# Phase-table work moved from GpSimd to VectorE, and the token-mixing pipeline re-buffered with separate coefficient tiles

A Trainium2 kernel in raw Bass, reviewed for correctness before it was run.

## The reference

~~~python
import numpy as np
import jax
import jax.numpy as jnp
def _softmax(x, axis=-1):
    return jax.nn.softmax(x, axis=axis)
def _gelu(x):
    return jax.nn.gelu(x, approximate=True)
def _silu(x):
    return jax.nn.silu(x)
def _sigmoid(x):
    return jax.nn.sigmoid(x)
def _layernorm(x, axis=-1, eps=1e-05):
    m = jnp.mean(x, axis=axis, keepdims=True)
    v = jnp.var(x, axis=axis, keepdims=True)
    return (x - m) / jnp.sqrt(v + eps)
def _scatter_add(tgt, idx, src, axis=0):
    return tgt.at[idx].add(src)
def _segment_sum(src, seg, n):
    return jax.ops.segment_sum(src, seg, n)
kernel_name = 'mk_vit_tower_d1_tok_img2048_r4_e84625'
def setup_inputs(seed: int=0):
    np.random.seed(seed)
    _w = jnp.asarray
    def _rec_inputs():
        import jax
        import jax.numpy as jnp
        _rk = jax.random.key(seed)
        x = -0.00178296 + 0.498989 * jax.random.normal(jax.random.fold_in(_rk, 1), (32, 256, 64, 2), jnp.float32)
        return x
    x = _rec_inputs()
    def _L0_tok_setup():
        import jax, jax.numpy as jnp
        import numpy as np
        H, N, CCH, LLEN = (256, 64, 1, 512)
        key = jax.random.key(seed)
        k1, k2 = jax.random.split(key, 2)
        log_dt = jax.random.uniform(k1, (H,), jnp.float32, float(np.log(0.001)), float(np.log(0.1)))
        C = 0.5 * jax.random.normal(k2, (CCH, H, N, 2), jnp.float32)
        log_w_real = jnp.full((H, N), float(np.log(0.5)), jnp.float32)
        w_imag = jnp.broadcast_to(np.pi * jnp.arange(N, dtype=jnp.float32), (H, N)) + jnp.zeros((H, N), jnp.float32)
        return {'C': C, 'log_dt': log_dt, 'log_w_real': log_w_real, 'w_imag': w_imag, 'L': LLEN}
    _L0_tok_all = _L0_tok_setup()
    _L0_tok_in = {k: v for k, v in _L0_tok_all.items() if k in ('log_dt', 'log_w_real', 'w_imag')}
    del _L0_tok_all
    def _L0_attn_setup():
        import jax, jax.numpy as jnp
        import numpy as np
        key = jax.random.key(seed)
        B, C, N = (8, 64, 512)
        x = jax.random.normal(key, (B, C, N), dtype=jnp.float32)
        return {'x': x}
    _L0_attn_all = _L0_attn_setup()
    _L0_attn_in = {k: v for k, v in _L0_attn_all.items() if k in ()}
    del _L0_attn_all
    def _L0_ffn_setup():
        import jax, jax.numpy as jnp
        import numpy as np
        B, S, D, E, FF, TOPK = (4, 512, 512, 8, 128, 2)
        key = jax.random.key(seed)
        k0, k1, k2, k3, k4 = jax.random.split(key, 5)
        x = jax.random.normal(k0, (B, S, D), dtype=jnp.float32)
        router_w = jax.random.normal(k1, (E, D), dtype=jnp.float32) * 0.02
        w1 = jax.random.normal(k2, (E, D, FF), dtype=jnp.float32) * 0.02
        w2 = jax.random.normal(k3, (E, FF, D), dtype=jnp.float32) * 0.02
        w3 = jax.random.normal(k4, (E, D, FF), dtype=jnp.float32) * 0.02
        return {'x': x, 'router_w': router_w, 'w1': w1, 'w2': w2, 'w3': w3}
    _L0_ffn_all = _L0_ffn_setup()
    _L0_ffn_in = {k: v for k, v in _L0_ffn_all.items() if k in ('router_w', 'w1', 'w2', 'w3')}
    del _L0_ffn_all
    return {'x': x, 'L0_tok_log_dt': _L0_tok_in['log_dt'], 'L0_tok_log_w_real': _L0_tok_in['log_w_real'], 'L0_tok_w_imag': _L0_tok_in['w_imag'], 'L0_ffn_router_w': _L0_ffn_in['router_w'], 'L0_ffn_w1': _L0_ffn_in['w1'], 'L0_ffn_w2': _L0_ffn_in['w2'], 'L0_ffn_w3': _L0_ffn_in['w3']}
def reference(x, L0_tok_log_dt, L0_tok_log_w_real, L0_tok_w_imag, L0_ffn_router_w, L0_ffn_w1, L0_ffn_w2, L0_ffn_w3):
    import jax
    import jax.numpy as jnp
    def _L0_tok_ref(C, log_dt, log_w_real, w_imag, L):
        import jax, jax.numpy as jnp
        import numpy as np
        H, N, CCH, LLEN = (256, 64, 1, 512)
        dt = jnp.exp(log_dt)
        Cc = C[..., 0] + 1j * C[..., 1]
        w = -jnp.exp(log_w_real) + 1j * w_imag
        dtA = w * dt[:, None]
        K = dtA[:, :, None] * jnp.arange(L)
        Cm = Cc * (jnp.exp(dtA) - 1.0) / w
        K = jnp.einsum('chn,hnl->chl', Cm, jnp.exp(K))
        return 2 * K.real
    def _L0_attn_ref(x):
        import jax, jax.numpy as jnp
        import numpy as np
        scores = jnp.einsum('bci,bcj->bij', x, x)
        weights = jax.nn.softmax(scores, axis=-1)
        context = jnp.einsum('bij,bcj->bci', weights, x)
        return context
    def _L0_ffn_ref(x, router_w, w1, w2, w3):
        import jax, jax.numpy as jnp
        import numpy as np
        B, S, D, E, FF, TOPK = (4, 512, 512, 8, 128, 2)
        bsz, seq, dim = x.shape
        num_experts = router_w.shape[0]
        x_flat = x.reshape(-1, dim)
        expert_scores = x_flat @ router_w.T
        top_scores, selected = jax.lax.top_k(expert_scores, TOPK)
        top_scores = jax.nn.softmax(top_scores.astype(jnp.float32), axis=-1).astype(x.dtype)
        flat_expert_idx = selected.reshape(-1)
        num_tokens_per_expert = jnp.bincount(flat_expert_idx, length=num_experts)
        sorted_indices = jnp.argsort(flat_expert_idx, stable=True)
        scatter_indices = sorted_indices // TOPK
        x_gathered = x_flat[scatter_indices]
        scores_sorted = top_scores.reshape(-1)[sorted_indices]
        xb = x_gathered.astype(jnp.bfloat16)
        gs = num_tokens_per_expert.astype(jnp.int32)
        w1b = w1.astype(jnp.bfloat16)
        w2b = w2.astype(jnp.bfloat16)
        w3b = w3.astype(jnp.bfloat16)
        x1 = jax.lax.ragged_dot(xb, w1b, gs)
        x3 = jax.lax.ragged_dot(xb, w3b, gs)
        h = jax.nn.silu(x1) * x3
        routed = jax.lax.ragged_dot(h, w2b, gs).astype(x.dtype)
        weighted = routed * scores_sorted[:, None]
        out_flat = jnp.zeros_like(x_flat).at[scatter_indices].add(weighted)
        return out_flat.reshape(bsz, seq, dim)
    h = _L0_tok_ref(x, L0_tok_log_dt, L0_tok_log_w_real, L0_tok_w_imag, 512)
    h = h + _L0_attn_ref(_layernorm(h, axis=-1))
    h = h + _L0_ffn_ref(_layernorm(h, axis=-1), L0_ffn_router_w, L0_ffn_w1, L0_ffn_w2, L0_ffn_w3)
    return h
_drawn_inputs = setup_inputs
def setup_inputs(seed=0):
    import zlib
    import numpy as np
    out = dict(_drawn_inputs(seed))
    spreads = {'L0_tok_log_w_real': (-0.6931471824645996, 0.2)}
    factors = {'L0_ffn_router_w': 3.686, 'L0_ffn_w1': 3.312, 'L0_ffn_w2': 3.242, 'L0_ffn_w3': 3.251}
    for name, (base, spread) in spreads.items():
        noise = np.random.default_rng([zlib.crc32(name.encode()), seed]).standard_normal(out[name].shape)
        drawn = base * np.exp(spread * noise) if base else spread * noise
        out[name] = jnp.asarray(drawn.astype(out[name].dtype))
    for name, factor in factors.items():
        out[name] = (out[name] * factor).astype(out[name].dtype)
    return out
~~~

## The kernel before

This version passed the check below.

Parts that the change does not touch are left out, as marked.

~~~python
import math
import concourse.bass as bass
from concourse import mybir
from contextlib import ExitStack
F32 = mybir.dt.float32
BF16 = mybir.dt.bfloat16
F16 = mybir.dt.float16
I32 = mybir.dt.int32
U32 = mybir.dt.uint32
ALU = mybir.AluOpType
ACT = mybir.ActivationFunctionType
AX_X = mybir.AxisListType.X
P = 128
FINE = 128
FINE_LO = 16
EPS = 1e-5
DMA = 16
TURN = 6.2831850
HALF_TURN = 3.1415925
ROUND = 12582912.0
LOG2E = 1.0 / math.log(2.0)
TWO_PI = 2.0 * math.pi
LN2_PARTS = (0.693359375, math.log(2.0) - 0.693359375)
TWO_PI_PARTS = (6.28125, 1.9340515136718750e-3, TWO_PI - 6.28125 - 1.9340515136718750e-3)
TAYLOR = [1.0 / math.factorial(k) for k in range(7, 0, -1)]
HALVINGS = 6
EXPM1_LOW = -32.0
GROUP = 8
class Chain:
    def __init__(self, engine, semaphore, start=0):
        self.engine, self.semaphore, self.start, self.count = engine, semaphore, start, 0
    def step(self, instruction, held=None):
# ... lines 33 to 35 left out
        if held is not None:
            self.engine.sem_inc(held, 1)
def transpose(nc, out, in_, ident, start=True, stop=True):
    return nc.tensor.matmul(out, in_, ident, is_transpose=True, start=start, stop=stop, skip_group_check=True)
def build_tables(nc, D, T, sem):
    H = D["log_dt"].shape[0]
    N = D["w_imag"].shape[0]
    M = T["coarse_a"].shape[1] + 1
    POWERS = [a0 for a0 in range(FINE_LO)] + [FINE_LO * a1 for a1 in range(FINE // FINE_LO)] \
        + [FINE * m for m in range(1, M)]
    HI0 = FINE_LO
    CO0 = HI0 + FINE // FINE_LO
    ALL = len(POWERS)
    inputs_here = sem("inputs_here")
    consts_set = sem("consts_set")
    pool_chain = sem("pool_chain")
    v_chain = sem("v_chain")
    turns_known = sem("turns_known")
    re_ready = sem("re_ready")
    angle_ready = sem("angle_ready")
    decay_ready = sem("decay_ready")
    lo_turns = sem("lo_turns")
    hi_turns = sem("hi_turns")
    sines_ready = sem("sines_ready")
    waves_ready = sem("waves_ready")
    abs_ready = sem("abs_ready")
    hi_scaled = sem("hi_scaled")
    with nc.Block() as block:
        @block.sync
        def _(sp):
            sp.dma_start(T["logs"][:, 0:H],
                         D["log_dt"].rearrange("(a h) -> a h", a=1).to_broadcast([P, H])).then_inc(inputs_here, DMA)
            for half in range(2):
                rows = slice(half * N, (half + 1) * N)
                sp.dma_start(T["w_imag"][rows, :], D["w_imag"][:, :]).then_inc(inputs_here, DMA)
                sp.dma_start(T["decay"][rows, :], D["log_w_real"][:, :]).then_inc(inputs_here, DMA)
            sp.dma_start(T["router_t"][:], D["router_t"].rearrange("(k p) e -> p k e", p=P)).then_inc(inputs_here, DMA)
        @block.gpsimd
        def _(pool):
            G = nc.gpsimd
            chain = Chain(pool, pool_chain)
            chain.step(G.memset(T["ident"][:], 0.0))
            chain.step(G.affine_select(out=T["ident"][:], in_=T["ident"][:], compare_op=ALU.not_equal, fill=1.0,
                                       base=0, pattern=[[-1, P]], channel_multiplier=1))
            chain.step(G.iota(T["ids_int"][:], pattern=[[1, T["expert_ids"].shape[1]]], base=0, channel_multiplier=0))
            G.tensor_copy(T["ident_b"][:], T["ident"][:]).then_inc(consts_set, 1)
            G.tensor_copy(T["ident16"][:], T["ident"][:]).then_inc(consts_set, 1)
            pool.wait_ge(inputs_here, 6 * DMA)
            rest = T["router_t"][:]
            for part in range(3):
                now = T["router_parts"][:, :, part, :]
                chain.step(G.tensor_copy(now, rest))
                if part < 2:
                    chain.step(G.tensor_tensor(rest, rest, now, ALU.subtract))
            G.tensor_copy(T["expert_ids"][:], T["ids_int"][:]).then_inc(consts_set, 1)
            G.memset(T["minus_half"][:], -0.5).then_inc(consts_set, 1)
            G.memset(T["quarter"][:], 0.5 * HALF_TURN).then_inc(consts_set, 1)
            pool.wait_ge(turns_known, 1)
            hi = slice(HI0, ALL)
            for i in range(HI0, ALL):
                G.tensor_scalar(T["frac"][:, i, :], T["turns"][:], float(POWERS[i]), None, ALU.mult)
                last = G.tensor_scalar(T["whole"][:, i, :], T["turns"][:], float(POWERS[i]), ROUND, ALU.mult, ALU.add)
            chain.step(last)
            chain.step(G.tensor_scalar(T["whole"][:, hi, :], T["whole"][:, hi, :], ROUND, None, ALU.subtract))
            G.tensor_tensor(T["frac"][:, hi, :], T["frac"][:, hi, :], T["whole"][:, hi, :], ALU.subtract)\
                .then_inc(hi_turns, 1)
            pool.wait_ge(waves_ready, 1)
            hi = slice(HI0, CO0)
            G.tensor_tensor(T["cosine"][:, hi, :], T["cosine"][:, hi, :], T["size"][:, hi, :], ALU.mult)
            G.tensor_tensor(T["frac"][:, hi, :], T["frac"][:, hi, :], T["size"][:, hi, :], ALU.mult).then_inc(hi_scaled, 1)
            co = slice(CO0, ALL)
            G.tensor_tensor(T["coarse_a"][:], T["cosine"][:, co, :], T["size"][:, co, :], ALU.mult)
            G.tensor_tensor(T["coarse_b"][:], T["frac"][:, co, :], T["size"][:, co, :], ALU.mult).then_inc(consts_set, 1)
            pool.wait_ge(consts_set, 6)
            G.tensor_scalar(T["coarse_b"][0:N, :, :], T["coarse_b"][0:N, :, :], -1.0, None, ALU.mult)
            pool.wait_ge(waves_ready, 2)
            G.tensor_tensor(T["lo_cos"][:], T["cosine"][:, 0:FINE_LO, :], T["size"][:, 0:FINE_LO, :], ALU.mult)\
                .then_inc(consts_set, 1)
        @block.vector
        def _(dve):
            V = nc.vector
            step = Chain(dve, v_chain).step
            def horner(q, r):
                step(V.tensor_scalar(q, r, TAYLOR[0], None, ALU.mult))
                for c in TAYLOR[1:]:
                    step(V.scalar_tensor_tensor(out=q, in0=q, scalar=c, in1=r, op0=ALU.add, op1=ALU.mult))
            dve.wait_ge(inputs_here, 6 * DMA)
            x, k, r, dt, ki = (T[n][:] for n in ("logs", "k", "r", "dt", "ki"))
            step(V.tensor_scalar(k, x, LOG2E, ROUND, ALU.mult, ALU.add))
            step(V.tensor_scalar(k, k, ROUND, -126.0, ALU.subtract, ALU.max))
            step(V.tensor_scalar(k, k, 127.0, None, ALU.min))
            step(V.scalar_tensor_tensor(out=r, in0=k, scalar=-LN2_PARTS[0], in1=x, op0=ALU.mult, op1=ALU.add))
            step(V.scalar_tensor_tensor(out=r, in0=k, scalar=-LN2_PARTS[1], in1=r, op0=ALU.mult, op1=ALU.add))
            horner(dt, r)
            step(V.tensor_scalar(ki, k, 127.0, None, ALU.add))
            step(V.tensor_scalar(ki, ki, 23, None, ALU.logical_shift_left))
            step(V.scalar_tensor_tensor(out=dt, in0=dt, scalar=1.0, in1=ki.bitcast(F32), op0=ALU.add, op1=ALU.mult))
            re, im, wi, decay, rad, turns = (T[n][:] for n in ("re", "im", "w_imag", "decay", "rad", "turns"))
            step(V.tensor_tensor(im, wi, dt, ALU.mult))
            step(V.tensor_scalar(k, im, 1.0 / TWO_PI, ROUND, ALU.mult, ALU.add))
            step(V.tensor_scalar(k, k, ROUND, None, ALU.subtract))
            step(V.scalar_tensor_tensor(out=rad, in0=k, scalar=-TWO_PI_PARTS[0], in1=im, op0=ALU.mult, op1=ALU.add))
            for part in TWO_PI_PARTS[1:]:
                step(V.scalar_tensor_tensor(out=rad, in0=k, scalar=-part, in1=rad, op0=ALU.mult, op1=ALU.add))
            step(V.tensor_scalar(turns, rad, 1.0 / TWO_PI, None, ALU.mult))
            V.sem_inc(turns_known, 1)
            dve.wait_ge(decay_ready, 1)
            step(V.scalar_tensor_tensor(out=re, in0=decay, scalar=-1.0, in1=dt, op0=ALU.mult, op1=ALU.mult))
            V.sem_inc(re_ready, 1)
            step(V.tensor_scalar(rad, rad, HALF_TURN, -HALF_TURN, ALU.min, ALU.max))
            V.sem_inc(angle_ready, 1)
            for i in range(HI0):
                last = V.tensor_scalar(T["whole"][:, i, :], turns, float(POWERS[i]), ROUND, ALU.mult, ALU.add)
            step(last)
            step(V.tensor_scalar(T["whole"][:, 0:HI0, :], T["whole"][:, 0:HI0, :], ROUND, None, ALU.subtract))
            for i in range(HI0):
                last = V.scalar_tensor_tensor(out=T["frac"][:, i, :], in0=turns, scalar=float(POWERS[i]),
                                              in1=T["whole"][:, i, :], op0=ALU.mult, op1=ALU.subtract)
            last.then_inc(lo_turns, 1)
            y, e = T["y"][:], T["e"][:]
            step(V.tensor_scalar(y, re, EXPM1_LOW, 0.5 ** HALVINGS, ALU.max, ALU.mult))
            horner(e, y)
            for _ in range(HALVINGS):
                step(V.scalar_tensor_tensor(out=e, in0=e, scalar=2.0, in1=e, op0=ALU.add, op1=ALU.mult))
            dve.wait_ge(sines_ready, 1)
            s, sh, er, ei = (T[n][:] for n in ("s", "sh", "er", "ei"))
            step(V.tensor_tensor(sh, sh, sh, ALU.mult))
            step(V.scalar_tensor_tensor(out=er, in0=e, scalar=1.0, in1=sh, op0=ALU.add, op1=ALU.mult))
            step(V.scalar_tensor_tensor(out=er, in0=er, scalar=-2.0, in1=e, op0=ALU.mult, op1=ALU.add))
            step(V.scalar_tensor_tensor(out=ei, in0=e, scalar=1.0, in1=s, op0=ALU.add, op1=ALU.mult))
            d, t, gr, gi = (T[n][:] for n in ("d", "t", "gr", "gi"))
            step(V.tensor_tensor(d, decay, decay, ALU.mult))
            step(V.tensor_tensor(t, wi, wi, ALU.mult))
            step(V.tensor_tensor(d, d, t, ALU.add))
            step(V.reciprocal(d, d))
            step(V.tensor_tensor(gr, ei, wi, ALU.mult))
            step(V.tensor_tensor(t, er, decay, ALU.mult))
            step(V.tensor_tensor(gr, gr, t, ALU.subtract))
            step(V.tensor_tensor(gi, ei, decay, ALU.mult))
            step(V.tensor_tensor(t, er, wi, ALU.mult))
            step(V.tensor_tensor(gi, gi, t, ALU.add))
            lo, hi = slice(0, N), slice(N, P)
            vr, vi = T["vr"], T["vi"]
            step(V.scalar_tensor_tensor(out=vr[lo, :], in0=gr[lo, :], scalar=2.0, in1=d[lo, :], op0=ALU.mult, op1=ALU.mult))
            step(V.scalar_tensor_tensor(out=vi[lo, :], in0=gi[lo, :], scalar=-2.0, in1=d[lo, :], op0=ALU.mult, op1=ALU.mult))
            step(V.scalar_tensor_tensor(out=vr[hi, :], in0=gi[hi, :], scalar=2.0, in1=d[hi, :], op0=ALU.mult, op1=ALU.mult))
            step(V.scalar_tensor_tensor(out=vi[hi, :], in0=gr[hi, :], scalar=2.0, in1=d[hi, :], op0=ALU.mult, op1=ALU.mult))
            dve.wait_ge(waves_ready, 2)
            step(V.tensor_tensor(T["lo_sin"][:], T["frac"][:, 0:HI0, :], T["size"][:, 0:HI0, :], ALU.mult))
            dve.wait_ge(hi_scaled, 1)
            a, b, u = T["hi_a"][:], T["hi_b"][:], T["size"][:, HI0:CO0, :]
# ... lines 187 to 193 left out
            step(V.tensor_tensor(u, si, vrb, ALU.mult))
            step(V.scalar_tensor_tensor(out=b, in0=b, scalar=-1.0, in1=u, op0=ALU.mult, op1=ALU.subtract))
        @block.scalar
        def _(act):
            S = nc.scalar
            act.wait_ge(inputs_here, 6 * DMA)
            S.activation(T["decay"][:], T["decay"][:], ACT.Exp).then_inc(decay_ready, 1)
            act.wait_ge(re_ready, 1)
            for i in range(ALL):
                S.activation(T["size"][:, i, :], T["re"][:], ACT.Exp, scale=float(POWERS[i]))
            act.wait_ge(angle_ready, 1)
            S.activation(T["s"][:], T["rad"][:], ACT.Sin)
            S.activation(T["sh"][:], T["rad"][:], ACT.Sin, scale=0.5).then_inc(sines_ready, 1)
            act.wait_ge(consts_set, 5)
            for n, (turns, part) in enumerate(((hi_turns, slice(HI0, ALL)), (lo_turns, slice(0, HI0)))):
                act.wait_ge(turns, 1)
                S.activation(T["cosine"][:, part, :], T["frac"][:, part, :], ACT.Abs).then_inc(abs_ready, 1)
                act.wait_ge(abs_ready, n + 1)
                S.activation(T["frac"][:, part, :], T["frac"][:, part, :], ACT.Sin, scale=TURN)
                S.activation(T["cosine"][:, part, :], T["cosine"][:, part, :], ACT.Sin, scale=-TURN,
                             bias=T["quarter"][:, 0:1]).then_inc(waves_ready, 1)
def mix_tokens(nc, D, T, W, PS, sem):
    H = D["log_dt"].shape[0]
    N = D["w_imag"].shape[0]
    M = T["coarse_a"].shape[1] + 1
    B = D["c"].shape[3]
    GROUPS = H // GROUP
    HALF = GROUP // 2
    A1 = FINE // FINE_LO
    c_here = [sem(f"c_here{p}") for p in range(2)]
    q_part_ready = sem("q_part_ready")
    p_part_ready = sem("p_part_ready")
    q_first = sem("q_first")
    p_first = sem("p_first")
    q_ready = sem("q_ready")
    p_ready = sem("p_ready")
    products_ready = sem("products_ready")
    products_stored = sem("products_stored")
    def c_count(g, p):
        return (g - p) * 2 * DMA + 4 * DMA
    def fine(table, q):
        return T[table][:, :, bass.ds(q * HALF, HALF)].rearrange("p a h -> p h a")
    def low(table, q):
        return fine(table, q).unsqueeze(2).to_broadcast([P, HALF, A1, FINE_LO])
    def high(table, q):
        return fine(table, q).unsqueeze(3).to_broadcast([P, HALF, A1, FINE_LO])
    def coarse(table, g):
        return T[table][:, :, bass.ds(g * GROUP, GROUP)].unsqueeze(3).to_broadcast([P, M - 1, GROUP, B])
    def over_steps(c):
        return c.unsqueeze(1).to_broadcast([P, M - 1, GROUP, B])
    with nc.Block() as block:
        @block.sync
        def _(sp):
            def load(g, p):
                for half in range(2):
                    rows = slice(half * N, (half + 1) * N)
                    for to, part in ((W["p"][p][rows, 0, :, :], half), (W["swapped"][p][rows, :, :], 1 - half)):
                        sp.dma_start(to, D["c"][part, :, bass.ds(g * GROUP, GROUP), :]).then_inc(c_here[p], DMA)
            load(0, 0)
            load(1, 1)
            with sp.Fori(1, GROUPS // 2) as i:
                for p in range(2):
                    sp.wait_ge(products_ready, 2 * (2 * i + p - 1))
                    load(2 * i + p, p)
        @block.gpsimd
        def _(pool):
            G = nc.gpsimd
            def group(g, p, first):
                pool.wait_ge(c_here[p], c_count(g, p))
                if not first:
                    pool.wait_ge(p_ready, g - 1)
                G.tensor_tensor(W["p_part"][p][:], coarse("coarse_b", g), over_steps(W["swapped"][p][:]), ALU.mult)\
                    .then_inc(p_part_ready, 1)
                for s in range(2):
                    q = 2 * g + s
                    if not first or p:
                        pool.wait_ge(q_ready, q - 1)
                    G.tensor_tensor(W["q_part"][s][:], high("hi_b", q), low("lo_sin", q), ALU.mult)\
                        .then_inc(q_part_ready, 1)
            group(0, 0, True)
            group(1, 1, True)
            with pool.Fori(1, GROUPS // 2) as i:
                for p in range(2):
                    group(2 * i + p, p, False)
        @block.scalar
        def _(act):
            S = nc.scalar
            with act.Fori(0, GROUPS // 2) as i:
                for n in range(4):
                    q = 4 * i + n
                    act.wait_ge(products_ready, q + 1)
                    S.activation(T["h_t"][:, :, :, bass.ds(q * HALF, HALF)].rearrange("a b m h -> a h m b"),
                                 PS[n][:].rearrange("a (h m b) -> a h m b", h=HALF, m=M), ACT.Copy)\
                        .then_inc(products_stored, 1)
        @block.vector
        def _(dve):
            V = nc.vector
            def group(g, p, first):
                def q_start(s):
                    q = 2 * g + s
                    if not first or p:
                        dve.wait_ge(products_ready, q - 1)
                    V.tensor_tensor(W["q"][s][:], high("hi_a", q), low("lo_cos", q), ALU.mult).then_inc(q_first, 1)
                def q_end(s):
                    q = 2 * g + s
                    dve.wait_ge(q_part_ready, q + 1)
                    dve.wait_ge(q_first, q + 1)
                    V.tensor_tensor(W["q"][s][:], W["q"][s][:], W["q_part"][s][:], ALU.add).then_inc(q_ready, 1)
                dve.wait_ge(c_here[p], c_count(g, p))
                V.tensor_tensor(W["p"][p][:, 1:M, :, :], coarse("coarse_a", g), over_steps(W["p"][p][:, 0, :, :]), ALU.mult)\
                    .then_inc(p_first, 1)
                q_start(0)
                dve.wait_ge(p_part_ready, g + 1)
                dve.wait_ge(p_first, g + 1)
                V.tensor_tensor(W["p"][p][:, 1:M, :, :], W["p"][p][:, 1:M, :, :], W["p_part"][p][:], ALU.add)\
                    .then_inc(p_ready, 1)
                q_end(0)
                q_start(1)
                q_end(1)
            group(0, 0, True)
            group(1, 1, True)
            with dve.Fori(1, GROUPS // 2) as i:
                for p in range(2):
                    group(2 * i + p, p, False)
        @block.tensor
        def _(pe):
            def group(g, p, first):
                pe.wait_ge(p_ready, g + 1)
                for s in range(2):
                    q = 2 * g + s
                    pe.wait_ge(q_ready, q + 1)
                    if not first:
                        pe.wait_ge(products_stored, q - 3)
                    for h in range(HALF):
                        last = nc.tensor.matmul(PS[2 * p + s][:, h * P:(h + 1) * P],
                                                W["q"][s][:, h, :, :].rearrange("p a1 a0 -> p (a1 a0)"),
                                                W["p"][p][:, :, s * HALF + h, :], start=True, stop=True)
                    last.then_inc(products_ready, 1)
            group(0, 0, True)
            group(1, 1, True)
            with pe.Fori(1, GROUPS // 2) as i:
                for p in range(2):
                    group(2 * i + p, p, False)
def tower(nc, D, T, W, PS, sem, out):
    B = D["c"].shape[3]
    E = D["w1"].shape[0]
    L = D["w1"].shape[1]
    M = L // FINE
    HC = D["log_dt"].shape[0] // P
    LC = L // P
    HALF = E // 2
    A, F, G_BANK, O_BANK = PS[0:2], PS[2:6], PS[6], PS[7]
    turned16 = PS[6][:].bitcast(F16)
    turned_b = PS[6][:].bitcast(BF16)
    weights_here = sem("weights_here")
    h_here = sem("h_here")
# ... lines 350 to 406 left out
    with nc.Block() as block:
        @block.sync
        def _(sp):
            def step(t, u, v, a):
                if a is not None:
                    sp.wait_ge(x_turned, HC * a)
                    sp.dma_start(W["h"][:], T["h_t"][:, bass.ds(a, 1), :, :].rearrange("a o m h -> a (o m) h"))\
                        .then_inc(h_here, DMA)
                for b, c in ((v, 1), (u, 0)):
                    if b is not None:
                        sp.wait_ge(result_ready, HC * b + c + 1)
                        sp.dma_start(out[bass.ds(b, 1), c * P:(c + 1) * P, :].rearrange("o p l -> (o p) l"),
                                     row(b, c)).then_inc(stored, DMA)
            run(sp, step)
            sp.wait_ge(stored, DMA * HC * B)
        @block.gpsimd
        def _(pool):
            G = nc.gpsimd
            for e in range(E):
                for w, name in enumerate(("w1", "w3")):
                    pool.dma_start(W["up"][:, :, e // HALF, w, (e % HALF) * P:(e % HALF + 1) * P],
                                   D[name][e, :, :].rearrange("(k p) f -> p k f", p=P)).then_inc(weights_here, DMA)
            pool.dma_start(W["down"][:], D["w2"].rearrange("e f d -> f e d")).then_inc(weights_here, DMA)
            def step(t, u, v, a):
                def norm(b, n, c):
                    count = norms(b, n, c)
                    scale = W["scale"][:, n, c:c + 1]
                    pool.wait_ge(moments_ready, count)
                    pool.sem_inc(pool_held, 1)
                    G.tensor_scalar(scale, W["moments"][:, n, c, 1:2], EPS, None, ALU.add).then_inc(scale_ready, 1)
                    pool.wait_ge(scale_ready, 2 * count - 1)
                    G.tensor_tensor(scale, scale, T["minus_half"][:], ALU.pow).then_inc(scale_ready, 1)
                    pool.wait_ge(scale_ready, 2 * count)
                    pool.sem_inc(pool_held, 1)
                    G.tensor_scalar(W["shift"][:, n, c:c + 1], W["moments"][:, n, c, 0:1], -1.0, scale,
                                    ALU.mult, ALU.mult).then_inc(norm_ready, 1)
                if a is not None:
                    for c in range(HC):
                        norm(a, 0, c)
                    for c in range(HC):
                        pool.wait_ge(x_hi_ready, HC * a + c + 1)
                        G.tensor_tensor(W["x_lo"][:, c, :], W["whole"][:, c, :], W["x_hi"][:, c, :], ALU.subtract)\
                            .then_inc(x_lo_ready, 1)
                if t is not None:
                    for c in range(HC):
                        norm(t, 1, c)
                    for c in range(HC):
                        pool.wait_ge(y_hi_ready, HC * t + c + 1)
                        G.tensor_tensor(W["y_lo"][:, c, :], W["whole"][:, c, :], W["y_hi"][:, c, :], ALU.subtract)\
                            .then_inc(y_lo_ready, 1)
            run(pool, step)
        @block.tensor
        def _(pe):
            mm = nc.tensor.matmul
            ident, ident16, ident_b = T["ident"][:], T["ident16"][:], T["ident_b"][:]
            def step(t, u, v, a):
# ... lines 463 to 485 left out
                def turn_h(c):
                    if c == 0:
                        pe.wait_ge(h_here, DMA * (a + 1))
                    if t is not None:
                        pe.wait_ge(p_lo_ready, LC * t + c + 3)
# ... lines 491 to 494 left out
                def context(c):
# ... lines 496 to 504 left out
                    last.then_inc(context_ready, 1)
                def turn_x(part, n, ready, turned):
                    pe.wait_ge(ready, HC * a + HC)
                    if t is not None:
# ... lines 509 to 527 left out
                def router(c):
# ... lines 529 to 537 left out
                    if c == HC - 1:
                        last.then_inc(router_ready, 1)
                def up(c, half):
                    if isinstance(u, int) and u == 0:
                        pe.wait_ge(weights_here, DMA * (2 * E + 1))
                        if c == 1:
                            pe.wait_ge(hidden_ready, half + 1)
                    else:
                        pe.wait_ge(hidden_ready, 4 * u + 2 * c + half - 1)
                    for w in range(2):
                        for k in range(LC):
# ... lines 549 to 617 left out
        def _(act):
            S = nc.scalar
            def step(t, u, v, a):
                def exp(i):
                    act.wait_ge(max_ready, LC * t + i + 1)
                    S.activation(W["probs"][:, i, :], A[min(i, 1)][:], ACT.Exp, bias=W["neg_max"][:, i:i + 1],
                                 accum_out=W["row_sum"][:, i:i + 1]).then_inc(exp_ready, 1)
                def copy_yt():
                    act.wait_ge(y_turned, HC * u + 2)
                    S.activation(W["yt"][:, 1, :, :, :], turned16.rearrange("l (n k t) -> l n k t", n=2, k=LC), ACT.Copy)\
                        .then_inc(yt_act, 1)
                def probs_hi(i):
                    act.wait_ge(probs_turned, LC * t + i + 1)
                    S.activation(W["p_hi"][:, :, i * P:(i + 1) * P],
                                 A[i // 3][:].rearrange("j (k i) -> j k i", k=LC), ACT.Copy).then_inc(p_hi_ready, 1)
                def silu(c, half):
                    act.wait_ge(up_ready, 4 * u + 2 * c + half + 1)
                    S.activation(W["silu"][:, half, :], F[2 * half][:], ACT.Silu).then_inc(silu_ready, 1)
                def keep_h(c):
                    act.wait_ge(moments_ready, norms(a, 0, c))
                    S.activation(row(a, c), A[c][:], ACT.Copy)
                def normalise(n, b, c, source, hi, ready):
                    act.wait_ge(norm_ready, norms(b, n, c))
                    for to in ("whole", hi):
                        last = S.activation(W[to][:, c, :], source, ACT.Identity, bias=W["shift"][:, n, c:c + 1],
# ... lines 643 to 652 left out
                if u is not None:
                    act.wait_ge(gap_ready, u + 1)
                    S.activation(W["gap_exp"][:], W["gap"][:], ACT.Exp).then_inc(gap_exp_ready, 1)
                if t is not None:
# ... lines 657 to 678 left out
                if a is not None:
                    act.wait_ge(x_lo_turned, a + 1)
                    S.activation(W["xt_lo"][:], A[1][:].bitcast(F16).rearrange("j (c k n) -> j c k n", c=HC, k=LC),
                                 ACT.Copy).then_inc(xt_lo_ready, 1)
                if t is not None:
                    normalise(1, t, 1, row(t, 1), "y_hi", y_hi_ready)
            run(act, step)
        @block.vector
        def _(dve):
            V = nc.vector
            GATE_STEPS = 8
            def step(t, u, v, a):
# ... lines 691 to 705 left out
                def probs_lo(i):
                    dve.wait_ge(p_hi_ready, LC * t + i + 1)
                    cols = slice(i * P, (i + 1) * P)
                    V.tensor_tensor(W["p_lo"][:, :, cols], A[i // 3][:].rearrange("j (k i) -> j k i", k=LC),
                                    W["p_hi"][:, :, cols], ALU.subtract).then_inc(p_lo_ready, 1)
                def copy_yt():
                    dve.wait_ge(y_turned, HC * u + 1)
                    V.tensor_copy(W["yt"][:, 0, :, :, :], turned16.rearrange("l (n k t) -> l n k t", n=2, k=LC))\
                        .then_inc(yt_dve, 1)
                def top_two():
                    dve.wait_ge(router_ready, u + 1)
                    V.tensor_reduce(W["logits"][:], O_BANK[:, 0:HC * 3 * E].rearrange("n (c s e) -> n c e s", c=HC, s=3),
                                    AX_X, ALU.add).then_inc(router_read, 1)
                    dve.wait_ge(router_read, u + 1)
                    dve.sem_inc(dve_held, 1)
                    V.max(W["top"][:, 0, :], W["logits"][:, 0, :])
                    gates.step(V.max(W["top"][:, 1, :], W["logits"][:, 1, :]))
                    V.tensor_tensor(W["gap"][:], W["top"][:, :, 1], W["top"][:, :, 0], ALU.subtract).then_inc(gap_ready, 1)
                    V.max_index(W["index"][:, 0, :], W["top"][:, 0, :], W["logits"][:, 0, :])
                    gates.step(V.max_index(W["index"][:, 1, :], W["top"][:, 1, :], W["logits"][:, 1, :]))
                    gates.step(V.tensor_copy(W["index_f"][:], W["index"][:, :, 0:2]))
                def gate():
# ... lines 728 to 736 left out
                    gates.step(V.tensor_tensor(W["gates"][:], W["picked"][:, 0, :, :], W["picked"][:, 1, :, :], ALU.add))
                def hidden(c, half):
                    dve.wait_ge(silu_ready, 4 * u + 2 * c + half + 1)
                    for e in range(HALF):
                        last = V.scalar_tensor_tensor(
# ... lines 742 to 749 left out
                def add_context(c):
                    dve.wait_ge(context_ready, HC * t + c + 1)
                    V.tensor_tensor(row(t, c), A[c][:], row(t, c), ALU.add).then_inc(h2_ready, 1)
                    dve.wait_ge(h2_ready, HC * t + c + 1)
                    dve.sem_inc(dve_held, 1)
                    moments(1, t, c, row(t, c))
                def result(b, c):
                    dve.wait_ge(down_ready, HC * b + c + 1)
                    V.tensor_tensor(row(b, c), O_BANK[:], row(b, c), ALU.add).then_inc(result_ready, 1)
                gates = Chain(dve, gate_chain, GATE_STEPS * u) if u is not None else None
                if t is not None:
# ... lines 761 to 812 left out
def build(nc, D, out):
    B, H, L = out.shape
    N = D["w_imag"].shape[0]
    E, LD, FF = D["w1"].shape
    M = L // FINE
    HC, LC = H // P, L // P
    assert 2 * N == P and FF == P and LD == L and M * B == P
    with ExitStack() as ctx:
        def sem(name):
            return ctx.enter_context(nc.semaphore(name))
        def tiles(stack, shapes):
            return {n: stack.enter_context(nc.sbuf_tensor(n, shape, dt)) for n, (shape, dt) in shapes.items()}
        T = tiles(ctx, {
# ... lines 826 to 830 left out
        PS = [ctx.enter_context(nc.psum_tensor(f"bank{i}", [P, 512], F32)) for i in range(8)]
        with ExitStack() as token_stack:
            HI = FINE // FINE_LO
            T.update(tiles(token_stack, {
                "lo_cos": ([P, FINE_LO, H], F32), "lo_sin": ([P, FINE_LO, H], F32),
                "hi_a": ([P, HI, H], F32), "hi_b": ([P, HI, H], F32),
                "coarse_a": ([P, M - 1, H], F32), "coarse_b": ([P, M - 1, H], F32), "quarter": ([P, 1], F32),
            }))
            flat = T["h_t"][:].rearrange("a b m h -> a (b m h)")
            at = 0
            S = dict(T)
            for n in ("logs", "k", "r", "dt", "ki", "w_imag", "decay", "re", "im", "rad", "turns", "y", "e", "s", "sh",
                      "er", "ei", "d", "t", "gr", "gi", "vr", "vi"):
                S[n] = flat[:, at:at + H]
                at += H
            powers = FINE_LO + HI + M - 1
            for n in ("whole", "frac", "size"):
                S[n] = flat[:, at:at + powers * H].rearrange("p (a h) -> p a h", a=powers)
                at += powers * H
            S["cosine"] = S["whole"]
            S["ki"] = S["ki"].bitcast(I32)
            S["ids_int"] = flat[:, at:at + E].bitcast(I32)
            build_tables(nc, D, S, sem)
            with ExitStack() as work_stack:
                W = {n: [work_stack.enter_context(nc.sbuf_tensor(f"{n}_{p}", shape, F32)) for p in range(2)]
                     for n, shape in (("q", [P, GROUP // 2, HI, FINE_LO]), ("q_part", [P, GROUP // 2, HI, FINE_LO]),
                                      ("p", [P, M, GROUP, B]), ("p_part", [P, M - 1, GROUP, B]),
                                      ("swapped", [P, GROUP, B]))}
                mix_tokens(nc, D, T, W, PS, sem)
        with ExitStack() as tower_stack:
            W = tiles(tower_stack, {
                "up": ([P, LC, 2, 2, E // 2 * FF], BF16), "down": ([P, E, L], BF16), "h": ([P, M, H], F32),
                "whole": ([P, HC, L], F32), "x_hi": ([P, HC, L], F16), "x_lo": ([P, HC, L], F16),
                "xt_hi": ([P, HC, LC, P], F16), "xt_lo": ([P, HC, LC, P], F16),
                "probs": ([P, LC, L], F32), "p_hi": ([P, LC, L], F16), "p_lo": ([P, LC, L], F16),
                "y_hi": ([P, HC, L], F16), "y_lo": ([P, HC, L], F16),
                "yt": ([P, HC, 2, LC, P], F16), "silu": ([P, 2, 512], F32),
                "hidden": ([P, HC, E, FF], BF16), "hidden_t": ([P, HC, E, P], BF16),
                "stats": ([P, HC, 6], F32), "moments": ([P, 2, HC, 2], F32), "scale": ([P, 2, HC], F32),
                "shift": ([P, 2, HC], F32), "neg_max": ([P, LC], F32), "row_sum": ([P, LC], F32),
                "row_inv": ([P, LC], F32), "logits": ([P, HC, E], F32), "top": ([P, HC, 8], F32),
                "index": ([P, HC, 8], U32), "index_f": ([P, HC, 2], F32), "gap": ([P, HC], F32),
                "gap_exp": ([P, HC], F32), "weight": ([P, 2, HC], F32), "picked": ([P, 2, HC, E], F32),
                "gates": ([P, HC, E], F32), "warm": ([P, 1], F32),
            })
            W["rows"] = T["h_t"][:].rearrange("p b m h -> p b (m h)").rearrange("p b (c l) -> p b c l", c=HC)
            tower(nc, D, T, W, PS, sem, out)
_OUT = (32, 256, 512)
def kernel(**inputs):
    import numpy as _np
    import concourse.bacc as _bacc
    from concourse import mybir as _mybir
    from concourse.bass_utils import run_bass_kernel_spmd as _run
    laid = {
        "c": _np.ascontiguousarray(_np.transpose(_np.asarray(inputs["x"]), (3, 2, 1, 0))),
# ... lines 886 to 894 left out
    D = {n: nc.dram_tensor(f"in_{n}", a.shape, _mybir.dt.from_np(a.dtype), kind="ExternalInput").ap()
         for n, a in laid.items()}
    out = nc.dram_tensor("out_0", _OUT, _mybir.dt.float32, kind="ExternalOutput").ap()
# ... lines 898 to 901 left out
~~~

## The change

The phase reduction for the high and coarse powers leaves GpSimd. VectorE now computes both the high and the low parts in one loop, high part first, so that ScalarE can start its sines early. In token mixing, the coefficients land in a tile of their own, `W["c"]`, and ScalarE copies step 0 into `W["p"]`. The next load then waits only for the three readers of the coefficients and no longer for the matmuls. is followed by the buffers: `p_part` drops to a single buffer, and ScalarE is staggered so that it runs ahead of its consumer.

~~~diff
--- before.py
+++ after.py
@@ -49,9 +49,8 @@
     inputs_here = sem("inputs_here")
     consts_set = sem("consts_set")
     pool_chain = sem("pool_chain")
     v_chain = sem("v_chain")
-    turns_known = sem("turns_known")
     re_ready = sem("re_ready")
     angle_ready = sem("angle_ready")
     decay_ready = sem("decay_ready")
     lo_turns = sem("lo_turns")
@@ -89,17 +88,8 @@
                     chain.step(G.tensor_tensor(rest, rest, now, ALU.subtract))
             G.tensor_copy(T["expert_ids"][:], T["ids_int"][:]).then_inc(consts_set, 1)
             G.memset(T["minus_half"][:], -0.5).then_inc(consts_set, 1)
             G.memset(T["quarter"][:], 0.5 * HALF_TURN).then_inc(consts_set, 1)
-            pool.wait_ge(turns_known, 1)
-            hi = slice(HI0, ALL)
-            for i in range(HI0, ALL):
-                G.tensor_scalar(T["frac"][:, i, :], T["turns"][:], float(POWERS[i]), None, ALU.mult)
-                last = G.tensor_scalar(T["whole"][:, i, :], T["turns"][:], float(POWERS[i]), ROUND, ALU.mult, ALU.add)
-            chain.step(last)
-            chain.step(G.tensor_scalar(T["whole"][:, hi, :], T["whole"][:, hi, :], ROUND, None, ALU.subtract))
-            G.tensor_tensor(T["frac"][:, hi, :], T["frac"][:, hi, :], T["whole"][:, hi, :], ALU.subtract)\
-                .then_inc(hi_turns, 1)
             pool.wait_ge(waves_ready, 1)
             hi = slice(HI0, CO0)
             G.tensor_tensor(T["cosine"][:, hi, :], T["cosine"][:, hi, :], T["size"][:, hi, :], ALU.mult)
             G.tensor_tensor(T["frac"][:, hi, :], T["frac"][:, hi, :], T["size"][:, hi, :], ALU.mult).then_inc(hi_scaled, 1)
@@ -137,22 +127,22 @@
             step(V.scalar_tensor_tensor(out=rad, in0=k, scalar=-TWO_PI_PARTS[0], in1=im, op0=ALU.mult, op1=ALU.add))
             for part in TWO_PI_PARTS[1:]:
                 step(V.scalar_tensor_tensor(out=rad, in0=k, scalar=-part, in1=rad, op0=ALU.mult, op1=ALU.add))
             step(V.tensor_scalar(turns, rad, 1.0 / TWO_PI, None, ALU.mult))
-            V.sem_inc(turns_known, 1)
             dve.wait_ge(decay_ready, 1)
             step(V.scalar_tensor_tensor(out=re, in0=decay, scalar=-1.0, in1=dt, op0=ALU.mult, op1=ALU.mult))
             V.sem_inc(re_ready, 1)
             step(V.tensor_scalar(rad, rad, HALF_TURN, -HALF_TURN, ALU.min, ALU.max))
             V.sem_inc(angle_ready, 1)
-            for i in range(HI0):
-                last = V.tensor_scalar(T["whole"][:, i, :], turns, float(POWERS[i]), ROUND, ALU.mult, ALU.add)
-            step(last)
-            step(V.tensor_scalar(T["whole"][:, 0:HI0, :], T["whole"][:, 0:HI0, :], ROUND, None, ALU.subtract))
-            for i in range(HI0):
-                last = V.scalar_tensor_tensor(out=T["frac"][:, i, :], in0=turns, scalar=float(POWERS[i]),
-                                              in1=T["whole"][:, i, :], op0=ALU.mult, op1=ALU.subtract)
-            last.then_inc(lo_turns, 1)
+            for first, end, done in ((HI0, ALL, hi_turns), (0, HI0, lo_turns)):
+                for i in range(first, end):
+                    last = V.tensor_scalar(T["whole"][:, i, :], turns, float(POWERS[i]), ROUND, ALU.mult, ALU.add)
+                step(last)
+                step(V.tensor_scalar(T["whole"][:, first:end, :], T["whole"][:, first:end, :], ROUND, None, ALU.subtract))
+                for i in range(first, end):
+                    last = V.scalar_tensor_tensor(out=T["frac"][:, i, :], in0=turns, scalar=float(POWERS[i]),
+                                                  in1=T["whole"][:, i, :], op0=ALU.mult, op1=ALU.subtract)
+                last.then_inc(done, 1)
             y, e = T["y"][:], T["e"][:]
             step(V.tensor_scalar(y, re, EXPM1_LOW, 0.5 ** HALVINGS, ALU.max, ALU.mult))
             horner(e, y)
             for _ in range(HALVINGS):
@@ -220,8 +210,9 @@
     GROUPS = H // GROUP
     HALF = GROUP // 2
     A1 = FINE // FINE_LO
     c_here = [sem(f"c_here{p}") for p in range(2)]
+    c_copied = sem("c_copied")
     q_part_ready = sem("q_part_ready")
     p_part_ready = sem("p_part_ready")
     q_first = sem("q_first")
     p_first = sem("p_first")
@@ -246,46 +237,64 @@
         def _(sp):
             def load(g, p):
                 for half in range(2):
                     rows = slice(half * N, (half + 1) * N)
-                    for to, part in ((W["p"][p][rows, 0, :, :], half), (W["swapped"][p][rows, :, :], 1 - half)):
-                        sp.dma_start(to, D["c"][part, :, bass.ds(g * GROUP, GROUP), :]).then_inc(c_here[p], DMA)
+                    for exchanged in range(2):
+                        sp.dma_start(W["c"][p][rows, exchanged, :, :], D["c"][half ^ exchanged, :, bass.ds(g * GROUP, GROUP), :]).then_inc(c_here[p], DMA)
             load(0, 0)
             load(1, 1)
             with sp.Fori(1, GROUPS // 2) as i:
                 for p in range(2):
-                    sp.wait_ge(products_ready, 2 * (2 * i + p - 1))
+                    for readers in (p_first, p_part_ready, c_copied):
+                        sp.wait_ge(readers, 2 * i + p - 1)
                     load(2 * i + p, p)
         @block.gpsimd
         def _(pool):
             G = nc.gpsimd
-            def group(g, p, first):
+            def p_part(g, p, first):
                 pool.wait_ge(c_here[p], c_count(g, p))
                 if not first:
-                    pool.wait_ge(p_ready, g - 1)
-                G.tensor_tensor(W["p_part"][p][:], coarse("coarse_b", g), over_steps(W["swapped"][p][:]), ALU.mult)\
+                    pool.wait_ge(p_ready, g)
+                G.tensor_tensor(W["p_part"][:], coarse("coarse_b", g), over_steps(W["c"][p][:, 1, :, :]), ALU.mult)\
                     .then_inc(p_part_ready, 1)
+            def q_parts(g, first):
                 for s in range(2):
                     q = 2 * g + s
-                    if not first or p:
+                    if not first:
                         pool.wait_ge(q_ready, q - 1)
                     G.tensor_tensor(W["q_part"][s][:], high("hi_b", q), low("lo_sin", q), ALU.mult)\
                         .then_inc(q_part_ready, 1)
-            group(0, 0, True)
-            group(1, 1, True)
-            with pool.Fori(1, GROUPS // 2) as i:
+            p_part(0, 0, True)
+            q_parts(0, True)
+            with pool.Fori(0, GROUPS // 2 - 1) as i:
                 for p in range(2):
-                    group(2 * i + p, p, False)
+                    p_part(2 * i + p + 1, 1 - p, False)
+                    q_parts(2 * i + p + 1, False)
+            p_part(GROUPS - 1, 1, False)
+            q_parts(GROUPS - 1, False)
         @block.scalar
         def _(act):
             S = nc.scalar
-            with act.Fori(0, GROUPS // 2) as i:
-                for n in range(4):
-                    q = 4 * i + n
+            def copy_c(g, p, first):
+                act.wait_ge(c_here[p], c_count(g, p))
+                if not first:
+                    act.wait_ge(products_ready, 2 * (g - 1))
+                S.activation(W["p"][p][:, 0, :, :], W["c"][p][:, 0, :, :], ACT.Copy).then_inc(c_copied, 1)
+            def store(g, p):
+                for s in range(2):
+                    q = 2 * g + s
                     act.wait_ge(products_ready, q + 1)
                     S.activation(T["h_t"][:, :, :, bass.ds(q * HALF, HALF)].rearrange("a b m h -> a h m b"),
-                                 PS[n][:].rearrange("a (h m b) -> a h m b", h=HALF, m=M), ACT.Copy)\
+                                 PS[2 * p + s][:].rearrange("a (h m b) -> a h m b", h=HALF, m=M), ACT.Copy)\
                         .then_inc(products_stored, 1)
+            copy_c(0, 0, True)
+            copy_c(1, 1, True)
+            with act.Fori(0, GROUPS // 2 - 1) as i:
+                for p in range(2):
+                    store(2 * i + p, p)
+                    copy_c(2 * i + p + 2, p, False)
+            store(GROUPS - 2, 0)
+            store(GROUPS - 1, 1)
         @block.vector
         def _(dve):
             V = nc.vector
             def group(g, p, first):
@@ -299,14 +308,14 @@
                     dve.wait_ge(q_part_ready, q + 1)
                     dve.wait_ge(q_first, q + 1)
                     V.tensor_tensor(W["q"][s][:], W["q"][s][:], W["q_part"][s][:], ALU.add).then_inc(q_ready, 1)
                 dve.wait_ge(c_here[p], c_count(g, p))
-                V.tensor_tensor(W["p"][p][:, 1:M, :, :], coarse("coarse_a", g), over_steps(W["p"][p][:, 0, :, :]), ALU.mult)\
+                V.tensor_tensor(W["p"][p][:, 1:M, :, :], coarse("coarse_a", g), over_steps(W["c"][p][:, 0, :, :]), ALU.mult)\
                     .then_inc(p_first, 1)
                 q_start(0)
                 dve.wait_ge(p_part_ready, g + 1)
                 dve.wait_ge(p_first, g + 1)
-                V.tensor_tensor(W["p"][p][:, 1:M, :, :], W["p"][p][:, 1:M, :, :], W["p_part"][p][:], ALU.add)\
+                V.tensor_tensor(W["p"][p][:, 1:M, :, :], W["p"][p][:, 1:M, :, :], W["p_part"][:], ALU.add)\
                     .then_inc(p_ready, 1)
                 q_end(0)
                 q_start(1)
                 q_end(1)
@@ -317,8 +326,9 @@
                     group(2 * i + p, p, False)
         @block.tensor
         def _(pe):
             def group(g, p, first):
+                pe.wait_ge(c_copied, g + 1)
                 pe.wait_ge(p_ready, g + 1)
                 for s in range(2):
                     q = 2 * g + s
                     pe.wait_ge(q_ready, q + 1)
@@ -853,10 +863,10 @@
             build_tables(nc, D, S, sem)
             with ExitStack() as work_stack:
                 W = {n: [work_stack.enter_context(nc.sbuf_tensor(f"{n}_{p}", shape, F32)) for p in range(2)]
                      for n, shape in (("q", [P, GROUP // 2, HI, FINE_LO]), ("q_part", [P, GROUP // 2, HI, FINE_LO]),
-                                      ("p", [P, M, GROUP, B]), ("p_part", [P, M - 1, GROUP, B]),
-                                      ("swapped", [P, GROUP, B]))}
+                                      ("p", [P, M, GROUP, B]), ("c", [P, 2, GROUP, B]))}
+                W["p_part"] = work_stack.enter_context(nc.sbuf_tensor("p_part", [P, M - 1, GROUP, B], F32))
                 mix_tokens(nc, D, T, W, PS, sem)
         with ExitStack() as tower_stack:
             W = tiles(tower_stack, {
                 "up": ([P, LC, 2, 2, E // 2 * FF], BF16), "down": ([P, E, L], BF16), "h": ([P, M, H], F32),
~~~

## The check

The check is the build for the chip, then a run in the instruction-level simulator with its race detector on. The run must end, and the outputs must be finite and agree with the reference within bounds. The ways it can end:

A. it passes
B. a data race: two accesses to the same memory (SBUF, PSUM or DRAM) that nothing orders, a PSUM bank conflict among them
C. a semaphore race: a wait that different increments can meet, or an increment or clear that is not ordered with a wait and can change what the wait sees
D. deadlock or hang: instructions wait on each other for ever, whether the build finds the cycle, the simulator stops, or the run times out
E. NaN or inf turns up in an output or on the way
F. wrong values: finite, but they differ from the reference by more than the check allows
G. a read of memory that was never written or still holds another tile's data, or an access out of bounds
H. the build refuses the kernel: no space, an operand or instruction that the hardware rules do not allow, or a check of the builder such as low-precision accumulation
I. the chip stops the program with an error

## The review, before the run

The sizes are GROUPS = 32, GROUP = 8, HALF = 4, M = 4, B = 32, N = 64.

**Least trusted place: VectorE's overwrite of `W["p"][p][:, 1:M]`.** Previously `c_here[p]` implied that the matmuls of group g-2 were done, because the load waited on `products_ready`. That wait is gone from the load, and `group` has no new wait before the first multiply. The ordering must come from elsewhere.
- In group g-1, `q_start(1)` has q = 2g-1 and runs `dve.wait_ge(products_ready, q - 1)`, which is 2(g-1). That is exactly the count after both halves of group g-2.
- It precedes group g in VectorE's program order.
- For g = 2 the wait sits in `group(1, 1, True)`. There `if not first or p` is true and the value is 2. Closed.

**`W["p"][p][:, 0]`.** ScalarE writes it in `copy_c` after `act.wait_ge(products_ready, 2 * (g - 1))`, so PE has finished group g-2. PE reads it after `pe.wait_ge(c_copied, g + 1)`. VectorE's slice 1:M does not overlap it.

**`W["c"][p]`.** Its readers are VectorE (`p_first`), GpSimd (`p_part_ready`) and ScalarE (`c_copied`). SP waits for all three at `2 * i + p - 1` = g-1, which is the count after group g-2. Load 2 waits for 1 and load 3 for 2.
- Each load adds 4·16 = 64 to `c_here[p]`, and `c_count` gives 64, 128, and so on.
- Every waiter on one count has passed before the next load on that semaphore is issued, so no foreign increment can meet a wait.

**Single `p_part`.** GpSimd waits `p_ready >= g`, met by the add of group g-1, which is the last reader. VectorE waits `p_part_ready >= g + 1`.

**`q_part[s]`.** The wait is `q_ready >= q - 1`, so the reader at q-2 is done. Group 1 waits for 1 and 2. Only group 0 skips the wait, when the buffers are fresh.

**Trip counts.** GpSimd covers group 0, then groups 1 to 30 in fifteen trips with buffer `1 - p`, then group 31; the parities match. ScalarE copies 0 and 1, then pairs store(0..29) with copy(2..31), then stores 30 and 31. `PS[2 * p + s]` equals the old `PS[n]`. PE still waits `products_stored >= q - 3` for bank reuse.

**Deadlock.**
- `copy_c(g+2)` sits before `store(g+1)` on ScalarE. It needs load g+2, which needs `p_first`, `p_part` and `copy_c` of group g, and none of those needs `store(g+1)`.
- PE group g needs `copy_c(g)` and the store of g-2, both earlier.
- `p_part(g)` needs VectorE's add of g-1, whose inputs GpSimd issued earlier.
- No cycle was found.

**Tables.** `cosine` aliases `whole`. ScalarE's `Abs` overwrites `whole[hi]` only after `hi_turns`, which is on VectorE's last read of that slice. VectorE is then on `whole[lo]`, which is disjoint.
- Incrementing from the last instruction of the loop is the form the passing low part already used.
- GpSimd now reaches the tables through `waves_ready >= 1`, which follows ScalarE's sines and so `hi_turns`. Nothing else waited on `turns_known`.
- `consts_set` still reaches 5 before ScalarE's wait, 6 before the sign flip and 7 at `lo_cos`.

**Numerics.** The high part uses the same product, rounding constant and subtraction as before, so |frac| ≤ 0.5 and the sine argument stays in range. The fused VectorE form is the one the low part used.

**Layout and space.** `half ^ exchanged` gives the same real and imaginary placement as the old `half` and `1 - half`. All 128 rows and both planes are written before any read. `c` (2 × 2 KiB) plus `p_part` (3 KiB) takes 7 KiB, against 8 KiB before. One semaphore is added and one removed.

**Build rules.** In the changed lines all SBUF and PSUM operands are fp32 and start at partition 0, apart from the half-row DMA destinations, which keep the old row split. The new index expressions have forms the loops already used.

Chances: A 91%, B 4%, C 1%, D 1%, E 0.5%, F 1%, G 0.5%, H 0.8%, I 0.2%.

Forecast: A

## The result

The version passed the check.

## Which parts matter

Each of these was run through the same check:

- the change without its part at lines 53 to 101 (from `turns_known = sem("turns_known")`) of the kernel before: deadlocked ("DeadlockException: Deadlock detected! / simulate(): machine quiescent with 23 timeline(s) still parked — deadlock: /   core 0 I-303: parked on SemWait { wait: SyncWait { sync_type: semaphore, id: 113, ant_name: Some("hi_scaled"), wait_mode: sem_ge_imm, wait_value: Some(1), wait_reg: None }, receive_overhead_ns: 7 }")

## Why

**What the run decides.** The full change passed. The change without its part at lines 53 to 101 deadlocked, with a timeline parked on `hi_scaled` at wait value 1. That trial keeps GpSimd's `pool.wait_ge(turns_known, 1)`, while VectorE has already lost `V.sem_inc(turns_known, 1)`.

In code order, VectorE's `dve.wait_ge(hi_scaled, 1)` comes after its `lo_sin` multiply. The increment it needs is on GpSimd's multiply of `frac[hi]`, which stands after the wait on `turns_known`. GpSimd can never leave that wait, so VectorE is parked. That `hi_scaled` is starved this way is read from the code; the printed text shows one of the 23 parked timelines. The wait and the increment therefore had to go together. The work behind the wait had to go too: left on GpSimd without its wait, it would have written the same slices as VectorE with nothing to order the two (not run).

**Phase tables.** VectorE now writes `whole` and `frac` for the high slice and signals with `last.then_inc(done, 1)`, where `done` is `hi_turns` first. ScalarE's `Abs` overwrites the high slice of `cosine`, which aliases `whole`, only after `act.wait_ge(turns, 1)`. By then VectorE works on the low slice, which is disjoint. GpSimd touches the high slice only after `pool.wait_ge(waves_ready, 1)`. Signalling from the subtraction of ROUND, before the `frac` loop, would have let ScalarE overwrite `whole` while VectorE still read it (not run).

**`W["p"][p][:, 1:M]`.** The load of group g no longer waits for the matmuls of group g-2, so `c_here` no longer implies that they are done. VectorE's order comes from `q_start(1)` of group g-1. There q = 2g-1, and `dve.wait_ge(products_ready, q - 1)` waits for 2(g-1), both halves of every group up to g-2. Starting the multiply of group g before that `q_start` would have raced with PE (not run).

**`W["p"][p][:, 0]`.** ScalarE writes it behind `act.wait_ge(products_ready, 2 * (g - 1))`. In the loop, the preceding `store` of group g-2 has already waited for the same count. PE reads it behind `pe.wait_ge(c_copied, g + 1)`. Without that wait, `p_ready` would not cover ScalarE's copy (not run).

**`W["c"][p]`.** Three engines read it, and `for readers in (p_first, p_part_ready, c_copied)` waits for all three at g-1, the count once group g-2 is read. The same waits guard `c_here[p]`: each reader passed its wait before it signalled, so the next load's increments cannot satisfy a pending wait. Dropping one reader would have left its read of `W["c"][p]` and its wait on `c_here[p]` unordered with the next load (not run).

**Single `p_part`.** `pool.wait_ge(p_ready, g)` waits for the add of group g-1, the last reader. Keeping the old g-1, or the old first-use exemption for group 1, would have let GpSimd overwrite data not yet added (not run). The peeled loop exempts group 0 only.

**Liveness.** On ScalarE, `copy_c(g+2)` precedes `store(g+1)`. It needs the load of g+2, which needs the three readers of group g, and a `products_ready` count that `store(g)` has just seen. Matmuls of group g need stores only up to group g-2. None of these needs `store(g+1)`.

**Numerics.** The high part forms the same product, rounds with the same constant and subtracts, now fused as the low part already was.

**Not settled.** The mixing part was not run without its pieces, so no run shows that each new wait is needed. No timing is shown either.

## On a chip

The pass leaves open whether one increment on the last of a run of VectorE instructions covers the landing of every earlier write of that run, as `last.then_inc(done, 1)` relies on. The Trainium skill's VectorE page says that a drain between instructions is not a data-visibility fence for a later VectorE read without a semaphore; nothing shown measures this cross-engine case. Speed on a chip rests on nothing shown.

## The review in hindsight

The forecast was right. The deciding step was to ask what replaced the load's wait on `products_ready`. The review found it in VectorE's own order: "q = 2g-1 and runs `dve.wait_ge(products_ready, q - 1)`, which is 2(g-1)", and it checked the first use at g = 2. It also noted that the three-reader wait protects the `c_here` counts.

"Nothing else waited on `turns_known`" closed the risk that the left-out run shows: a remaining waiter on that semaphore stops the tables.

One gap is small. The deadlock argument follows `copy_c(g+2)` through the load, but does not take up its own wait on `products_ready`. That wait is harmless, because `store(g)` just before it in the loop has already waited for the same count.

## What to carry to other kernels

When work moves from one engine to another and its handoff semaphore goes, check what else the wait ordered, and remove the wait and its increment together: a wait left without its increment stops everything after it on that engine, and the tool may name a different semaphore further down. When a load stops waiting for the last consumer, list each buffer which that wait also protected, and find another wait in program order for each. When a double buffer becomes single, recount the reuse wait (here it rose by one) and recheck which first uses may skip it.
